# A change to a kernel

A Trainium2 kernel in raw Bass. Each change is traced through the code before it is run; then its result is given, and at the end why.

## The inputs

From the reference program:

~~~python
kernel_name = 'mk_xattn_seq_d2_seqx_r8_a2e3fc'
~~~

The reference program's inputs, by name, type and shape:

~~~text
x: float32 [4, 256, 256]
ctx_2048: float32 [4, 64, 256]
mask_Bx1xSxS2_ff0: float32 [4, 1, 256, 64]
L0_xattn_Wq: float32 [256, 256]
L0_xattn_bq: float32 [256]
L0_xattn_Wk: float32 [256, 64]
L0_xattn_bk: float32 [64]
L0_xattn_Wv: float32 [256, 64]
L0_xattn_bv: float32 [64]
L0_xattn_Wo: float32 [256, 256]
L0_xattn_bo: float32 [256]
L0_xattn_gamma: float32 [256]
L0_xattn_beta: float32 [256]
L1_xattn_ln1_scale: float32 [256]
L1_xattn_ln1_offset: float32 [256]
L1_xattn_wq1: float32 [256, 2048]
L1_xattn_bq1: float32 [2048]
L1_xattn_wk1: float32 [256, 2048]
L1_xattn_bk1: float32 [2048]
L1_xattn_wv1: float32 [256, 2048]
L1_xattn_bv1: float32 [2048]
L1_xattn_wo1: float32 [2048, 256]
L1_xattn_bo1: float32 [256]
L1_xattn_bias_k1: float32 [1, 1, 16, 128]
L1_xattn_bias_v1: float32 [1, 1, 16, 128]
L1_xattn_ln2_scale: float32 [256]
L1_xattn_ln2_offset: float32 [256]
L1_xattn_wq2: float32 [256, 2048]
L1_xattn_bq2: float32 [2048]
L1_xattn_wk2: float32 [256, 2048]
L1_xattn_bk2: float32 [2048]
L1_xattn_wv2: float32 [256, 2048]
L1_xattn_bv2: float32 [2048]
L1_xattn_wo2: float32 [2048, 256]
L1_xattn_bo2: float32 [256]
L1_xattn_bias_k2: float32 [1, 1, 16, 128]
L1_xattn_bias_v2: float32 [1, 1, 16, 128]
L1_xattn_ln_mlp_scale: float32 [256]
L1_xattn_ln_mlp_offset: float32 [256]
L1_xattn_w_fc1: float32 [256, 1024]
L1_xattn_b_fc1: float32 [1024]
L1_xattn_w_fc2: float32 [1024, 256]
L1_xattn_b_fc2: float32 [256]
~~~

## The kernel

This version passes the check below. Parts that the changes do not touch are left out, as marked.

~~~python
from contextlib import ExitStack
import concourse.bass as bass
from concourse import mybir
F32, F32R = mybir.dt.float32, mybir.dt.float32r
ALU = mybir.AluOpType
ACT = mybir.ActivationFunctionType
AX_X = mybir.AxisListType.X
P = 128
B, S, S2, D = 4, 256, 64, 256
DC = D // P
TILES = B * S // P
NH, KVH, HD = 32, 8, 8
# ... lines 13 to 18 left out
CT = 32
LAYERS, H, K = 2, 16, 128
HP = H // 2
KEYS = S2 + 1
CK = B * S2
SLOTS = 4
# ... lines 25 to 29 left out
W_N = W_COL + 4
# ... lines 31 to 36 left out
SCALE0, SCALE1 = HD ** -0.5, K ** -0.5
N_FILLS = 8
WARM_UPS = 12
def some(n):
    return not (isinstance(n, int) and n <= 0)
def ln_of1(n):
    return TILES + n - 2
BATCHES = ((0, 2), (0, HALF), (HALF, HALF))
BATCH_END = (2, 2 + HALF, 2 + 2 * HALF)
def build(nc, x_tok, xT_d, ctxT_d, mask_d, w0_d, cols0_d, rows_d, heads_d, bo_d, ln_d, fc1_d, bfc1_d, fc2_d,
          blockmask_d, ident_d, out_d):
    with ExitStack() as ctx:
# ... lines 49 to 52 left out
        def over(name, shape, where, skip=0, dtype=F32R):
            return nc.alloc_sbuf_tensor_at(name, shape, dtype, offset=place[where] + 4 * skip)
# ... lines 55 to 62 left out
        X = sb("X", [P, TILES, D])
# ... lines 64 to 101 left out
        AC = sb("AC", [P, DC + 1, B, H, S2])
        VW = sb("VW", [P, B, HP, D])
        bo_rows = sb("bo_rows", [P, LAYERS, D])
        bias_acc = sb("bias_acc", [P, D])
        ln_all = sb("ln_all", [P, (LAYERS + 1) * 4])
        xn = [sb(f"xn{i}", [P, D]) for i in range(2)] + [over("xn2", [P, D], "oT0", 0, F32), over("xn3", [P, D], "y0", 0, F32)]
# ... lines 108 to 115 stand in the diff
        sm = sb("sm", [P, H])
        rs = sb("rs", [P, H])
        pT = pT0[:, 0:HP, :]
        fc1 = sb("fc1", [P, DC, F])
        bfc1 = sb("bfc1", [P, FC])
        fc2 = over("fc2", [P, FC, D], "kT0", 0, F32)
# ... lines 122 to 128 left out
        s_banks = pb("s_banks", [P, 4, 512])
        bank4 = pb("bank4", [P, 512])
        bank5 = pb("bank5", [P, 512])
        bank6 = pb("bank6", [P, 512])
        bank7 = pb("bank7", [P, 512])
# ... lines 134 to 137 left out
        o0_ps = bank7[:, :]
        oT0_ps = bank7[:, 0:D]
        wo0_ps = bank7[:, D:2 * D]
        v0_ps = bank5[:, 0:B * KVH * HD]
        first_q0_ps = [s_banks[:, 3, 0:S], bank7[:, 0:S]]
        first_hT_ps = [s_banks[:, 3, i * D:(i + 1) * D] for i in range(2)]
# ... lines 144 to 150 stand in the diff
            return kT_bank[layer][:, w % 2 * CK:w % 2 * CK + CK]
        def vT_ps(layer, w):
            return vT_bank[layer][:, w % 2 * CK:w % 2 * CK + CK]
        def ac_ps(layer, w):
# ... lines 155 to 159 left out
        sx_ps = s_banks[:, 0:2, :]
# ... lines 161 to 166 left out
        ident_in, bv_in, ln_in = (sem(n) for n in ("ident_in", "bv_in", "ln_in"))
# ... lines 168 to 176 left out
        s0_mm, sc0_done, mx0_done, sub0_done, exp0_done = (
            sem(n) for n in ("s0_mm", "sc0_done", "mx0_done", "sub0_done", "exp0_done"))
# ... lines 179 to 182 left out
        w_in = [sem(f"w_in{w}") for w in range(SLOTS)]
# ... lines 184 to 189 left out
        kT_mm, kT_out, vT_mm, vT_out, ac_mm, ac_out, bqk_mm, bqk_out = (
            sem(n) for n in ("kT_mm", "kT_out", "vT_mm", "vT_out", "ac_mm", "ac_out", "bqk_mm", "bqk_out"))
# ... lines 192 to 195 left out
        hT_mm, hT_out, s_mm, sx_done, mx_done, sub_done, exp_done, sm_done, rs_done, pm_done = (
            sem(n) for n in ("hT_mm", "hT_out", "s_mm", "sx_done", "mx_done", "sub_done", "exp_done", "sm_done",
                             "rs_done", "pm_done"))
        half_mm, half_sx, half_mx, half_sub, half_exp, half_sm, half_rs, half_pm = (
            sem(n) for n in ("half_mm", "half_sx", "half_mx", "half_sub", "half_exp", "half_sm", "half_rs", "half_pm"))
        pT_mm, pT_out, o_mm, x_done = (sem(n) for n in ("pT_mm", "pT_out", "o_mm", "x_done"))
# ... lines 202 to 252 left out
        def _(pool):
# ... lines 254 to 384 left out
            for half in range(TILES // HALF):
# ... lines 386 to 391 left out
                pool.wait_ge(m_done, BATCH_END[half + 1])
# ... lines 393 to 395 left out
        def _(act):
# ... lines 397 to 407 left out
            def q_out(b):
# ... lines 409 to 411 left out
                for c in range(DC):
                    nc.scalar.activation(qT0[:, c], q0_ps[c], ACT.Identity, bias=bq_s[:, c:c + 1],
                                         scale=SCALE0).then_inc(q0_out, 1)
            def exp0(i, p, c):
                act.wait_ge(sub0_done, DC * i + c + 1)
                x = sc0[p][:, c * RT * HT * S2:(c + 1) * RT * HT * S2]
                nc.scalar.activation(x, x, ACT.Exp).then_inc(exp0_done, 1)
# ... lines 419 to 424 left out
            def vo0_copy(i):
                act.wait_ge(pv0_mm, i + 1)
                nc.scalar.copy(vo0[:], vo0_ps.rearrange("p (j t) -> p j t", j=4)).then_inc(vo0_out, 1)
            def oT0_copy(i):
                act.wait_ge(oT0_mm, i + 1)
                nc.scalar.copy(oT0[:], oT0_ps.rearrange("p (c t) -> p c t", c=DC)).then_inc(oT0_out, 1)
            def kT_copies(h, w, layer=0):
                act.wait_ge(kT_mm, h + 2)
                for j in range(2):
                    nc.scalar.activation(kT[:, w + j], kT_ps(layer, w + j), ACT.Identity,
                                         bias=kv_cols[:, C_K, bass.ds(h + j, 1)]).then_inc(kT_out, 1)
            def vT_copies(h, w, layer=0):
                act.wait_ge(vT_mm, h + 2)
                for j in range(2):
                    nc.scalar.activation(vT[:, w + j], vT_ps(layer, w + j), ACT.Identity,
                                         bias=kv_cols[:, C_V, bass.ds(h + j, 1)]).then_inc(vT_out, 1)
            def ac_copy(h, hh, w, layer=0):
                act.wait_ge(ac_mm, h + 1)
                nc.scalar.copy(AC[:, 0:DC, :, hh, :].rearrange("p c b a t -> p c b (a t)"),
                               ac_ps(layer, w).rearrange("p c (b t) -> p c b t", b=B)).then_inc(ac_out, 1)
            def bqk_copy(k, hh, layer=0):
# ... lines 446 to 451 stand in the diff
                nc.scalar.copy(VW[rows_to, 1::2, hp, :].rearrange("p b a d -> p b (a d)"), vw_ps(layer, w)[S2:P])\
                    .then_inc(vw_odd_out, 1)
            def hT_out_of(ps, n, p, layer):
                at = 4 * layer
                for c in range(DC):
                    nc.scalar.activation(hT[p][:, c], ps[:, c * P:(c + 1) * P], ACT.Identity,
                                         bias=ln_all[:, at + DC + c:at + DC + c + 1],
                                         scale=ln_all[:, at + c:at + c + 1]).then_inc(hT_out, 1)
            def tile0(b, p, first=False, last=False):
                i = 2 * b + p
                w1, w2 = 2 * p, 2 * p + 1
                h1, h2 = SLOTS * b + w1, SLOTS * b + w2
                hp = bass.ds(i, 1)
                next_tile = not (last and p == 1)
                if not (first and p == 0):
                    kT_copies(h1, w1)
                pT0_copy(i, 0)
                vT_copies(h1, w1)
# ... lines 470 to 479 stand in the diff
                if p == 0 and not last:
                    q_out(b + 1)
# ... lines 482 to 494 stand in the diff
                act.wait_ge(q0_mm, c + 1)
                nc.scalar.activation(qT0[:, c], first_q0_ps[c], ACT.Identity, bias=bq_s[:, c:c + 1], scale=SCALE0)\
                    .then_inc(q0_out, 1)
            kT_copies(0, 0)
# ... lines 499 to 508 left out
            def hT_copies(n, p, layer):
                act.wait_ge(hT_mm, n + 1)
                act.wait_ge(s_mm, n - 1)
                hT_out_of(hT_ps, n, p, layer)
            def exp1(n):
                act.wait_ge(sub_done, n + 1)
                nc.scalar.activation(px[:], px[:], ACT.Exp, scale=SCALE1).then_inc(exp_done, 1)
            def pT_copies(n):
                for g in range(2):
                    act.wait_ge(pT_mm, 2 * n + g + 1)
# ... lines 519 to 522 left out
            def hTm_copies(i):
                act.wait_ge(hTm_mm, i + 2)
                at = 4 * LAYERS
                for t in range(i, i + 2):
                    if t >= 2:
                        act.wait_ge(hTm_lo, t - 1)
                    for c in range(DC):
                        nc.scalar.activation(hTm[t % 2][:, c], hTm_ps[t][:, c * P:(c + 1) * P],
                                             ACT.Identity, bias=ln_all[:, at + DC + c:at + DC + c + 1],
                                             scale=ln_all[:, at + c:at + c + 1]).then_inc(hTm_out, 1)
# ... lines 533 to 538 left out
            def attention(layer):
                def pair(n, first=False, last=False):
                    for p in range(2):
                        if last and p == 1 and layer + 1 < LAYERS:
# ... lines 543 to 552 stand in the diff
                            hTm_copies(0)
                        pT_copies(n + p)
                        if not last:
                            hT_copies(n + p + 2, p, layer)
                            if first and layer + 1 == LAYERS:
                                fc_high(2 * p)
                                fc_high(2 * p + 1)
                        elif layer + 1 < LAYERS:
                            hT_copies(n + p + 2, p, layer + 1)
# ... lines 562 to 569 stand in the diff
                pair(n0 + TILES - 2, last=True)
            attention(0)
            def pair1(k, at, w, last=False):
# ... lines 573 to 593 stand in the diff
                    k = half * FC + f
                    act.wait_ge(g_mm, k + 1)
                    if k >= GELUS:
# ... lines 597 to 602 left out
        def _(dve):
            dve.wait_ge(w0_in, 16)
            for c in range(DC):
                nc.vector.tensor_copy(
                    wk_rep[:, c].rearrange("p (k g d) -> p k g d", k=KVH, g=G),
                    w0[:, c, D:D + KVH * HD].rearrange("p (k d) -> p k d", k=KVH).unsqueeze(2)
                    .to_broadcast([P, KVH, G, HD])).then_inc(wkrep_done, 1)
# ... lines 610 to 613 left out
            for c in range(DC):
                dve.wait_ge(kT0_out, c + 1)
                nc.vector.tensor_tensor(
                    kblk[:, c], kT0[:, c, 0:S2].unsqueeze(1).to_broadcast([P, HT, S2]),
                    head_of_row[:, :].unsqueeze(2).to_broadcast([P, HT, S2]), ALU.mult).then_inc(kblk_done, 1)
            def tile_of(i):
                return X[:, bass.ds(i, 1), :].rearrange("p a d -> p (a d)")
            def ln_moments(x, n):
                if some(n):
                    dve.wait_ge(ln_done, n)
                nc.vector.bn_stats(stats[:], x).then_inc(ln_stats, 1)
                dve.wait_ge(ln_stats, n + 1)
                nc.vector.tensor_copy(carrier[:], stats[:, 0:1])
                nc.vector.bn_aggr(mv[:], stats[:]).then_inc(ln_mv, 1)
            def ln_normal(out, x, n):
                dve.wait_ge(ln_rstd, n + 1)
                nc.vector.tensor_scalar(out, x, mv[:, 0:1], rstd[:], ALU.subtract, ALU.mult).then_inc(ln_done, 1)
            def batch_moments(k):
                first, n = BATCHES[k]
                done = BATCH_END[k] - n
                if k:
                    dve.wait_ge(m_mv, done)
                for j in range(n):
                    nc.vector.bn_stats(stats4[:, j, :], tile_of(first + j)).then_inc(m_stats, 1)
                if k:
                    dve.wait_ge(m_done, done)
                for j in range(n):
                    dve.wait_ge(m_stats, done + j + 1)
                    nc.vector.bn_aggr(mv4[:, j, :], stats4[:, j, :]).then_inc(m_mv, 1)
            def batch_normal(k):
                first, n = BATCHES[k]
                dve.wait_ge(m_rstd, k + 1)
                for j in range(n):
                    if k == 1:
                        dve.wait_ge(hT_mm, LAYERS * TILES)
                    elif k == 2:
                        dve.wait_ge(hTm_mm, j + 1)
                    nc.vector.tensor_scalar(xn[j][:], tile_of(first + j), mv4[:, j, 0:1], rstd4[:, j:j + 1],
                                            ALU.subtract, ALU.mult).then_inc(m_done, 1)
# ... lines 653 to 657 left out
            def masked0(i, p, c):
# ... lines 659 to 661 left out
                nc.vector.tensor_tensor(half0(p, c), s0_ps.rearrange("p r (g t) -> p (r g) t", t=S2),
                                        mask[:, bass.ds(i, 1), :].to_broadcast([P, RT * HT, S2]), ALU.add)\
                    .then_inc(sc0_done, 1)
            def max0(i, p, c):
                dve.wait_ge(sc0_done, DC * i + c + 1)
                nc.vector.tensor_reduce(max_of0(c), half0(p, c), AX_X, ALU.max).then_inc(mx0_done, 1)
            def sub0(i, p, c):
                dve.wait_ge(mx0_done, DC * i + c + 1)
                nc.vector.tensor_tensor(half0(p, c), half0(p, c), max_of0(c).unsqueeze(2)
                                        .to_broadcast([P, RT * HT, S2]), ALU.subtract).then_inc(sub0_done, 1)
            def out0(i, p):
                dve.wait_ge(o0_mm, i + 1)
                o = o0_ps.rearrange("p (j e) -> p j e", e=CT)
                nc.vector.reciprocal(rden0[:].rearrange("p (j a) -> p j a", a=2), o[:, :, 2 * HD:2 * VO])\
                    .then_inc(rden0_done, 1)
                dve.wait_ge(rden0_done, i + 1)
                nc.vector.tensor_tensor(
                    o0[p][:].rearrange("p (j a d) -> p j a d", a=2, d=HD),
                    o[:, :, 0:2 * HD].rearrange("p j (a d) -> p j a d", a=2),
                    rden0[:].rearrange("p (j a) -> p j a", a=2).unsqueeze(3).to_broadcast([P, NH // 2, 2, HD]), ALU.mult)\
                    .then_inc(o0_done, 1)
            def residual0(i):
                dve.wait_ge(wo0_mm, i + 1)
                if some(i):
                    dve.wait_ge(ln_done, i)
                dve.wait_ge(xbo_done, i + 1)
                nc.vector.tensor_tensor(y0[:], wo0_ps, tile_of(i), ALU.add).then_inc(y0_done, 1)
                dve.wait_ge(y0_done, i + 1)
                ln_moments(y0[:], i)
            def normal0(i):
                if some(i):
                    dve.wait_ge(z1_done, i)
                ln_normal(z0[:], y0[:], i)
            def bias_v_add(h, w, layer):
                dve.wait_ge(w_in[w], (h - w) * 4 + 16)
                column = bias_v_at(h, layer)
                if isinstance(h, int) and h % H == 0:
                    if layer:
                        dve.wait_ge(out_bias_mm, layer)
                    nc.vector.tensor_scalar(bias_acc[:], ring[w][:, W_O:], column, None, ALU.mult)                        .then_inc(bias_added, 1)
                else:
                    dve.wait_ge(bias_added, h)
                    nc.vector.scalar_tensor_tensor(bias_acc[:], ring[w][:, W_O:], column, bias_acc[:],
                                                   ALU.mult, ALU.add).then_inc(bias_added, 1)
            def out_bias_of(layer):
                dve.wait_ge(out_bias_mm, layer + 1)
                dve.wait_ge(bo_in, 32)
                nc.vector.tensor_tensor(bo_rows[:, layer, :], bo_rows[:, layer, :], out_bias_ps, ALU.add)\
                    .then_inc(out_bias_done, 1)
            def vw_even(h, hp, w, layer=0):
                dve.wait_ge(vw_mm, h + 1)
# ... lines 713 to 718 stand in the diff
                h1, h2 = SLOTS * b + w1, SLOTS * b + w2
                hp = bass.ds(i, 1)
                next_tile = not (last and p == 1)
                if not next_tile:
                    dve.wait_ge(x1_done, 2)
                    batch_moments(0)
                if not (first and p == 0):
# ... lines 726 to 751 stand in the diff
            v_ps = v0_ps.rearrange("p (b k d) -> p b k d", b=B, k=KVH)
            bv = rows[:, 4 * D:].rearrange("p (k d) -> p k d", k=KVH).unsqueeze(1).to_broadcast([P, B, KVH, HD])
            for half in range(2):
                part = slice(S2 * half, S2 * half + S2)
                nc.vector.tensor_tensor(vblk[part, :, :, HD * half:HD * half + HD], v_ps[part], bv[part], ALU.add)\
# ... lines 757 to 770 left out
            def scores_out(n, b):
                dve.wait_ge(s_mm, n + 1)
                nc.vector.tensor_tensor(
                    sx[:, :, 0:S2], sx_ps.rearrange("p r (j t) -> p (r j) t", t=S2),
                    AC[:, DC, bass.ds(b, 1)].rearrange("p a h t -> p (a h) t"), ALU.add).then_inc(sx_done, 1)
                dve.wait_ge(sx_done, n + 1)
                nc.vector.tensor_reduce(mx[:], sx[:], AX_X, ALU.max).then_inc(mx_done, 1)
# ... lines 778 to 780 left out
            def sums(n):
                dve.wait_ge(exp_done, n + 1)
                nc.vector.tensor_reduce(sm[:], px[:], AX_X, ALU.add).then_inc(sm_done, 1)
                dve.wait_ge(sm_done, n + 1)
                nc.vector.reciprocal(rs[:], sm[:]).then_inc(rs_done, 1)
            def weights(n):
                dve.wait_ge(rs_done, n + 1)
                if some(n):
# ... lines 789 to 843 stand in the diff
                nc.vector.tensor_tensor(tile_of(i), tile_of(i), o_ps, ALU.add).then_inc(x_done, 1)
            def attention(layer):
                n0 = layer * TILES
                heads = layer * H + H
                def pair(b, first=False, last=False):
                    for p in range(2):
# ... lines 850 to 852 left out
                        ahead = p if last else i + 2
                        if first and p == 0:
                            first_tile(layer)
                            dve.wait_ge(hT_mm, n + 1)
# ... lines 857 to 868 left out
                        if last and p == 1 and not mlp:
                            dve.wait_ge(rs_done, n + 1)
                            dve.wait_ge(pT_mm, 2 * n)
# ... lines 872 to 874 left out
                        if not mlp:
                            dve.wait_ge(hT_mm, n + 1)
# ... lines 877 to 888 left out
            def pair1(k, at, w):
                h, hp = 2 * k, bass.ds(at, 1)
                for j in range(2):
                    bias_v_add(h + j, w + j, 1)
                    vw_even(h + j, hp, w + j, 1)
# ... lines 894 to 902 stand in the diff
                dve.wait_ge(g_out, k + 1)
                if k == FC:
                    dve.wait_ge(y_mm, HALF)
                nc.vector.tensor_copy(gTh[:, f], gelu[:, k % GELUS]).then_inc(g_hi, 1)
                dve.wait_ge(g_hi, k + 1)
                nc.vector.tensor_tensor(gTl[:, f], gelu[:, k % GELUS], gTh[:, f].bitcast(F32), ALU.subtract)\
                    .then_inc(g_lo, 1)
            def y_out(i):
                dve.wait_ge(xb2_done, i + 1)
                dve.wait_ge(y_mm, i + 1)
                nc.vector.tensor_tensor(tile_of(i), tile_of(i), y_ps[i % len(y_ps)], ALU.add).then_inc(y_done, 1)
# ... lines 914 to 916 left out
            dve.wait_ge(x_done, LAYERS * TILES)
# ... lines 918 to 929 left out
        def _(pe):
            def mm(out, lhsT, rhs, k=0, n=1, **kw):
                return nc.tensor.matmul(out, lhsT, rhs, start=(k == 0), stop=(k == n - 1), **kw)
# ... lines 933 to 947 left out
            def q0(b, i=None):
# ... lines 949 to 952 left out
                else:
                    pe.wait_ge(xt_in, 16)
                    if some(i):
                        pe.wait_ge(bqk_out, i)
# ... lines 957 to 1010 left out
            def turn_o0(i, p):
                pe.wait_ge(o0_done, i + 1)
                for c in range(DC):
                    last = nc.tensor.transpose(oT0_ps[:, c * P:(c + 1) * P], o0[p][:, c * P:(c + 1) * P], ident[:])
                last.then_inc(oT0_mm, 1)
            def wo0(i):
                pe.wait_ge(oT0_out, i + 1)
                for c in range(DC):
                    last = mm(wo0_ps, oT0[:, c], w0[:, c, D + 2 * KVH * HD:], c, DC, skip_group_check=True)
                last.then_inc(wo0_mm, 1)
            def keys(h, w, layer=0):
                pe.wait_ge(w_in[w], (h - w) * 4 + 16)
                if some(h):
                    pe.wait_ge(kT_out, h - w % 2)
                for c in range(DC):
                    last = mm(kT_ps(layer, w), ring[w][:, W_K + c * K:W_K + (c + 1) * K], ctxT[:, c], c, DC,
                              skip_group_check=True)
                last.then_inc(kT_mm, 1)
            def vals(h, w, layer=0):
                if some(h):
                    pe.wait_ge(vT_out, h - w % 2)
                for c in range(DC):
                    last = mm(vT_ps(layer, w), ring[w][:, W_V + c * K:W_V + (c + 1) * K], ctxT[:, c], c, DC,
                              skip_group_check=True)
                last.then_inc(vT_mm, 1)
            def ac(h, w, layer=0):
# ... lines 1037 to 1042 stand in the diff
                for j in range(DC):
                    last = mm(ac_ps(layer, w)[:, j], ring[w][:, W_QT + j * P:W_QT + (j + 1) * P], kT[:, w],
                              skip_group_check=True)
                last.then_inc(ac_mm, 1)
            def bqk(k, h, w, layer=0):
                pe.wait_ge(headcols, k + 1)
                if some(k):
                    pe.wait_ge(bqk_out, k)
                for j in range(2):
                    last = mm(bqk_ps(layer, w + j), bq_now[:, w + j:w + j + 1].to_broadcast([P, P]), kT[:, w + j], skip_group_check=True)
                last.then_inc(bqk_mm, 1)
            def vw(h, w, layer=0):
                pe.wait_ge(vT_out, h + 1)
                if layer == 1:
# ... lines 1057 to 1063 stand in the diff
                last.then_inc(vw_mm, 1)
            def hT_turn(ps, n, p):
                if isinstance(n, int) and n < 2:
                    pe.wait_ge(m_done, n + 1)
                else:
                    pe.wait_ge(ln_done, ln_of1(n) + 1)
# ... lines 1070 to 1075 stand in the diff
                h1, h2 = SLOTS * b + w1, SLOTS * b + w2
                next_tile = not (last and p == 1)
                if not (first and p == 0):
                    keys(h1, w1)
                    keys(h2, w2)
                    turn_back0(i - 1)
                turn0(i, p, 0)
                vals(h1, w1)
                vals(h2, w2)
                if not (first and p == 0):
# ... lines 1086 to 1110 stand in the diff
                    pe.wait_ge(hT_out, 2 * DC)
                bqk(i, h1, w1)
            keys(0, 0)
            keys(1, 1)
# ... lines 1115 to 1124 left out
            def hT_turn_ahead(n, p):
                pe.wait_ge(hT_out, DC * n)
                hT_turn(hT_ps, n, p)
            def scores(n, p, b):
                pe.wait_ge(hT_out, DC * n + DC)
                if some(n):
                    pe.wait_ge(sx_done, n)
                for half in range(2):
                    for c in range(DC):
                        last = mm(sx_ps[:, half], hT[p][:, c],
# ... lines 1135 to 1150 stand in the diff
                for j in range(4):
                    hp = 4 * g + j
                    last = nc.tensor.transpose(pT_ps[g][:, j * P:(j + 1) * P],
                                               pm[:, 2 * hp:2 * hp + 2, :].rearrange("p h t -> p (h t)"), ident[:])
                last.then_inc(pT_mm, 1)
            def bias_row(layer):
                pe.wait_ge(bias_added, (layer + 1) * H)
                mm(out_bias_ps, ones[:], bias_acc[:]).then_inc(out_bias_mm, 1)
# ... lines 1159 to 1162 left out
            def first_turn_values(n):
# ... lines 1164 to 1167 left out
                pe.wait_ge(half_pm, n // TILES * 2 + 1)
                half_turn(n, 0)
                values(n, 0, halfway=rest)
            def values(n, b, halfway=None):
                if some(n):
                    pe.wait_ge(x_done, n)
                for hp in range(HP):
                    if halfway and hp == HP // 2:
                        halfway()
                    if hp % 4 == 0:
                        pe.wait_ge(pT_out, 2 * n + hp // 4 + 1)
                    last = mm(o_ps, pT[:, hp], VW[:, bass.ds(b, 1), hp, :].rearrange("p a d -> p (a d)"), hp, HP)
                last.then_inc(o_mm, 1)
            def hTm_turn(i):
                if i == 0:
                    pe.wait_ge(hT_out, LAYERS * TILES * DC)
# ... lines 1184 to 1191 left out
            def fc1_product(half, f):
                if f == 0:
                    pe.wait_ge(fc_lo, 4)
                    pe.wait_ge(hTm_lo, (half + 1) * HALF)
                if half or f >= 2:
                    pe.wait_ge(g_out, half * FC + f - 1)
# ... lines 1198 to 1201 left out
            def attention(layer):
                n0 = layer * TILES
                heads = layer * H + H
                def pair(b, first=False, last=False):
                    n = n0 + 2 * b
                    mlp = last and layer + 1 == LAYERS
                    for p in range(2):
# ... lines 1209 to 1216 stand in the diff
                            scores(n + 2, 0, b + 1)
                        elif not mlp:
                            for w in range(2):
                                vals(heads + w, w, layer + 1)
# ... lines 1221 to 1223 left out
                        if last and p == 1 and not mlp:
                            pe.wait_ge(half_pm, 2)
# ... lines 1226 to 1235 left out
                        if mlp and p == 0:
                            hTm_turn(2)
                            values(n + p, b)
                            pe.wait_ge(sx_done, LAYERS * TILES)
                            for f in range(2):
# ... lines 1241 to 1273 stand in the diff
            pe.wait_ge(hT_out, DC * (TILES + 2))
# ... lines 1275 to 1282 stand in the diff
                    if half == 0 and f >= 6:
                        hTm_turn(2 * f - 8)
                    fc1_product(half, f)
                order = [(j, f) for j in range(2) for f in range(FC - 1)] + [(j, FC - 1) for j in range(2)] \
                    + [(j, f) for j in range(2, HALF) for f in range(FC)]
                for j, f in order:
# ... lines 1289 to 1291 left out
                    if j == 0:
                        pe.wait_ge(g_lo, half * FC + f + 1)
# ... lines 1294 to 1297 left out
def kernel(**inputs):
# ... lines 1299 to 1309 left out
    heads = np.zeros((LAYERS, H, P, W_N), np.float32)
# ... lines 1311 to 1353 left out
~~~

## The check

Each version is built for the chip and then run in the instruction-level simulator with its race detector on. The run must end, and the outputs must be finite and agree with the reference within bounds. A version can fail by a data race, a semaphore race, a deadlock, NaN or inf, wrong values, a read of memory that it has not written, or a refusal by the build. The simulator fills memory that was never written with NaN and refuses most reads of bytes that still belong to an earlier tile.

## Change 1, to the kernel above

~~~diff
--- before.py
+++ after.py
@@ -108,8 +108,8 @@
         hT = [over(f"hT{i}", [P, DC, P], "qT0", i * DC * P, F32) for i in range(2)]
         sx = sb("sx", [P, H, KEYS])
         pxm = sb("pxm", [P, 2, H * KEYS])
-        vo0 = over("vo0", [P, 4, P], "pxm", 0, F32)
-        vblk_now = over("vblk_now", [P, KVH, CT], "pxm", 4 * P, F32)
+        vo0 = over("vo0", [P, 4, P], "pxm", H * KEYS + HP * S2, F32)
+        vblk_now = over("vblk_now", [P, KVH, CT], "pxm", HP * KEYS, F32)
         px = pxm[:, 0, :].rearrange("p (h t) -> p h t", t=KEYS)
         pm = pxm[:, 1, 0:H * S2].rearrange("p (h t) -> p h t", t=S2)
         mx = sb("mx", [P, H])
@@ -144,7 +144,8 @@
         kT_bank = [bank4[:, :], s_banks[:, 2, :]]
         vT_bank = [bank5[:, :], s_banks[:, 3, :]]
         ac_bank = [[bank6[:, :], bank6[:, :]], [s_banks[:, 0, :], s_banks[:, 1, :]]]
-        vw_bank = [[bank6[:, :], bank6[:, :]], [bank5[:, :], bank7[:, :]]]
+        vw_bank = [[bank6[:, :], bank6[:, :]], [bank5[:, :], bank7[:, :]], [bank6[:, :], bank5[:, :]]]
+        first_sx_ps = [[s_banks[:, 0, :], s_banks[:, 1, :]], [bank6[:, :], s_banks[:, 3, :]]]
         bqk_bank = [s_banks[:, 3, :], bank4[:, :]]
         out_bias_ps = s_banks[:, 2, 0:D]
         def kT_ps(layer, w):
@@ -446,6 +447,9 @@
                 act.wait_ge(bqk_mm, k + 1)
                 nc.scalar.copy(AC[:, DC, :, hh, :], bqk_bank[layer].rearrange("p (h b t) -> p b h t", h=2, b=B))\
                     .then_inc(bqk_out, 1)
+            def first_exp(layer):
+                act.wait_ge(half_sub, layer + 1)
+                nc.scalar.activation(px[:, 0:HP], px[:, 0:HP], ACT.Exp, scale=SCALE1).then_inc(half_exp, 1)
             def vw_odd(h, hp, w, layer=0):
                 act.wait_ge(vw_mm, h + 1)
                 rows_to = slice(S2 * (w % 2), S2 * (w % 2) + S2)
@@ -470,10 +474,15 @@
                 if not (first and p == 0):
                     oT0_copy(i - 1)
                 pT0_copy(i, 1)
+                if not next_tile:
+                    act.wait_ge(ln_in, 16)
+                    act.wait_ge(hT_mm, 2)
+                    for n in range(2):
+                        hT_out_of(first_hT_ps[n], n, n, 0)
                 ac_copy(h1, bass.ds(h1, 1), w1)
                 pT0_copy(i, 2)
-                vw_odd(h1, hp, w1)
                 if next_tile:
+                    vw_odd(h1, hp, w1)
                     exp0(i + 1, 1 - p, 0)
                 pT0_copy(i, 3)
                 ac_copy(h2, bass.ds(h2, 1), w2)
@@ -482,13 +491,14 @@
                 if next_tile:
                     exp0(i + 1, 1 - p, 1)
                 else:
-                    act.wait_ge(ln_in, 16)
-                    act.wait_ge(hT_mm, 2)
-                    for n in range(2):
-                        hT_out_of(first_hT_ps[n], n, n, 0)
+                    first_exp(0)
                 vo0_copy(i)
-                vw_odd(h2, hp, w2)
+                if next_tile:
+                    vw_odd(h2, hp, w2)
                 bqk_copy(i, bass.ds(h1, 2))
+                if not next_tile:
+                    vw_odd(h1, hp, w1, 2)
+                    vw_odd(h2, hp, w2, 2)
             act.wait_ge(kv_cols_done, 2)
             act.wait_ge(bqs_done, 1)
             for c in range(DC):
@@ -543,10 +553,10 @@
                             act.wait_ge(kv_cols_done, 6)
                             kT_copies(layer * H + H, 0, layer + 1)
                         if first and p == 0:
-                            act.wait_ge(half_sub, layer + 1)
-                            nc.scalar.activation(px[:, 0:HP], px[:, 0:HP], ACT.Exp, scale=SCALE1).then_inc(half_exp, 1)
                             act.wait_ge(sub_done, n + 1)
                             nc.scalar.activation(px[:, HP:], px[:, HP:], ACT.Exp, scale=SCALE1).then_inc(exp_done, 1)
+                            if layer == 0:
+                                oT0_copy(TILES - 1)
                         else:
                             exp1(n + p)
                         if last and p == 0 and layer + 1 == LAYERS:
@@ -562,8 +572,6 @@
                         elif p == 0:
                             hTm_copies(2)
                 n0 = layer * TILES
-                if layer == 0:
-                    oT0_copy(TILES - 1)
                 pair(n0, first=True)
                 with act.Fori(1, B - 1) as b:
                     pair(b * 2 + n0)
@@ -573,21 +581,25 @@
                 h, hp = 2 * k, bass.ds(at, 1)
                 after = (w + 2) % SLOTS
                 ac_copy(h, bass.ds(2 * at, 1), w, 1)
-                vw_odd(h, hp, w, 1)
                 if not last:
+                    vw_odd(h, hp, w, 1)
                     kT_copies(h + 2, after, 1)
                 ac_copy(h + 1, bass.ds(2 * at + 1, 1), w + 1, 1)
-                vw_odd(h + 1, hp, w + 1, 1)
                 if not last:
+                    vw_odd(h + 1, hp, w + 1, 1)
                     vT_copies(h + 2, after, 1)
                 bqk_copy(k, bass.ds(2 * at, 2), 1)
+                if last:
+                    for j in range(2):
+                        vw_odd(h + j, hp, w + j, 1)
             vT_copies(H, 0, 1)
             act.wait_ge(o_mm, TILES)
             with act.Fori(SLOTS, LAYERS * SLOTS - 1) as r:
                 for k in range(2):
                     pair1(2 * r + k, 2 * r + k - HP, 2 * k)
-            for k in range(2):
-                pair1(LAYERS * HP - 2 + k, HP - 2 + k, 2 * k, last=k == 1)
+            pair1(LAYERS * HP - 2, HP - 2, 0)
+            first_exp(1)
+            pair1(LAYERS * HP - 1, HP - 1, 2, last=True)
             attention(1)
             for half in range(TILES // HALF):
                 for f in range(FC):
@@ -713,6 +725,38 @@
                 rows_to = slice(S2 * (w % 2), S2 * (w % 2) + S2)
                 nc.vector.tensor_copy(VW[rows_to, 0::2, hp, :].rearrange("p b a d -> p b (a d)"),
                                       vw_ps(layer, w)[0:S2]).then_inc(vw_even_out, 1)
+            def divide(h, done):
+                nc.vector.tensor_tensor(pm[:, h, :], px[:, h, 0:S2], rs[:, h].unsqueeze(2)
+                                        .to_broadcast([P, HP, S2]), ALU.mult).then_inc(done, 1)
+            def add_bqk(h, layer, half, done):
+                nc.vector.tensor_tensor(sx[:, h, 0:S2], first_sx_ps[layer][half].rearrange("p (j t) -> p j t", t=S2),
+                                        AC[:, DC, 0, h, :], ALU.add).then_inc(done, 1)
+            def maximum(h, done):
+                nc.vector.tensor_reduce(mx[:, h], sx[:, h, :], AX_X, ALU.max).then_inc(done, 1)
+            def subtract(h, done):
+                nc.vector.tensor_tensor(px[:, h, :], sx[:, h, :], mx[:, h].unsqueeze(2).to_broadcast([P, HP, KEYS]),
+                                        ALU.subtract).then_inc(done, 1)
+            def total(h, done):
+                nc.vector.tensor_reduce(sm[:, h], px[:, h, :], AX_X, ALU.add).then_inc(done, 1)
+            def first_half(layer):
+                h0 = slice(0, HP)
+                dve.wait_ge(bqk_out, layer * HP + HP // 2)
+                dve.wait_ge(half_mm, layer + 1)
+                add_bqk(h0, layer, 0, half_sx)
+                dve.wait_ge(half_sx, layer + 1)
+                maximum(h0, half_mx)
+                dve.wait_ge(half_mx, layer + 1)
+                subtract(h0, half_sub)
+            def first_half_weights(layer):
+                h0 = slice(0, HP)
+                dve.wait_ge(half_exp, layer + 1)
+                total(h0, half_sm)
+                dve.wait_ge(half_sm, layer + 1)
+                nc.vector.reciprocal(rs[:, h0], sm[:, h0]).then_inc(half_rs, 1)
+                if layer:
+                    dve.wait_ge(pT_mm, 2 * layer * TILES)
+                dve.wait_ge(half_rs, layer + 1)
+                divide(h0, half_pm)
             def tile0(b, p, first=False, last=False):
                 i = 2 * b + p
                 w1, w2 = 2 * p, 2 * p + 1
@@ -726,26 +770,29 @@
                     out0(i - 1, 1 - p)
                 if next_tile:
                     masked0(i + 1, 1 - p, 0)
+                else:
+                    batch_normal(0)
                 if not (first and p == 0):
                     residual0(i - 1)
                 if next_tile:
                     max0(i + 1, 1 - p, 0)
                     sub0(i + 1, 1 - p, 0)
-                else:
-                    batch_normal(0)
-                vw_even(h1, hp, w1)
                 if next_tile:
+                    vw_even(h1, hp, w1)
                     masked0(i + 1, 1 - p, 1)
                 if not (first and p == 0):
                     normal0(i - 1)
                 if next_tile:
                     max0(i + 1, 1 - p, 1)
                     sub0(i + 1, 1 - p, 1)
+                else:
+                    first_half(0)
                 bias_v_add(h1, w1, 0)
                 bias_v_add(h2, w2, 0)
-                vw_even(h2, hp, w2)
-                if not next_tile:
-                    out0(i, p)
+                if next_tile:
+                    vw_even(h2, hp, w2)
+                else:
+                    first_half_weights(0)
             dve.wait_ge(fills, N_FILLS)
             dve.wait_ge(bv_in, 16)
             dve.wait_ge(v0_mm, 1)
@@ -789,55 +836,34 @@
                     dve.wait_ge(pT_mm, 2 * n)
                 nc.vector.tensor_tensor(pm[:], px[:, :, 0:S2], rs[:].unsqueeze(2).to_broadcast([P, H, S2]),
                                         ALU.mult).then_inc(pm_done, 1)
-            def divide(h, done):
-                nc.vector.tensor_tensor(pm[:, h, :], px[:, h, 0:S2], rs[:, h].unsqueeze(2)
-                                        .to_broadcast([P, HP, S2]), ALU.mult).then_inc(done, 1)
             def first_tile(layer):
                 n = layer * TILES
-                h0, h1 = slice(0, HP), slice(HP, H)
-                def add_bqk(h, half, done):
-                    nc.vector.tensor_tensor(sx[:, h, 0:S2], sx_ps[:, half].rearrange("p (j t) -> p j t", t=S2),
-                                            AC[:, DC, 0, h, :], ALU.add).then_inc(done, 1)
-                def maximum(h, done):
-                    nc.vector.tensor_reduce(mx[:, h], sx[:, h, :], AX_X, ALU.max).then_inc(done, 1)
-                def subtract(h, done):
-                    nc.vector.tensor_tensor(px[:, h, :], sx[:, h, :], mx[:, h].unsqueeze(2).to_broadcast([P, HP, KEYS]),
-                                            ALU.subtract).then_inc(done, 1)
-                def total(h, done):
-                    nc.vector.tensor_reduce(sm[:, h], px[:, h, :], AX_X, ALU.add).then_inc(done, 1)
+                h1 = slice(HP, H)
+                w = SLOTS - 2
+                heads = layer * H + H - 2
                 dve.wait_ge(bqk_out, (layer + 1) * HP)
-                dve.wait_ge(half_mm, layer + 1)
-                add_bqk(h0, 0, half_sx)
-                dve.wait_ge(half_sx, layer + 1)
-                maximum(h0, half_mx)
                 dve.wait_ge(s_mm, n + 1)
-                add_bqk(h1, 1, sx_done)
-                dve.wait_ge(half_mx, layer + 1)
-                subtract(h0, half_sub)
+                add_bqk(h1, layer, 1, sx_done)
                 dve.wait_ge(sx_done, n + 1)
                 maximum(h1, mx_done)
                 dve.wait_ge(mx_done, n + 1)
                 subtract(h1, sub_done)
+                for j in range(2):
+                    vw_even(heads + j, bass.ds(HP - 1, 1), w + j, 1 if layer else 2)
                 if layer == 0:
-                    residual0(TILES - 1)
-                dve.wait_ge(half_exp, layer + 1)
-                total(h0, half_sm)
-                dve.wait_ge(half_sm, layer + 1)
-                nc.vector.reciprocal(rs[:, h0], sm[:, h0]).then_inc(half_rs, 1)
-                if some(n):
-                    dve.wait_ge(pT_mm, 2 * n)
-                dve.wait_ge(half_rs, layer + 1)
-                divide(h0, half_pm)
-                out_bias_of(layer)
-                if layer == 0:
-                    normal0(TILES - 1)
-                ln_moments(tile_of(2), ln_of1(n + 2))
+                    out0(TILES - 1, 1)
                 dve.wait_ge(exp_done, n + 1)
                 total(h1, sm_done)
                 dve.wait_ge(sm_done, n + 1)
                 nc.vector.reciprocal(rs[:, h1], sm[:, h1]).then_inc(rs_done, 1)
                 dve.wait_ge(rs_done, n + 1)
                 divide(h1, pm_done)
+                if layer == 0:
+                    residual0(TILES - 1)
+                out_bias_of(layer)
+                if layer == 0:
+                    normal0(TILES - 1)
+                ln_moments(tile_of(2), ln_of1(n + 2))
             def x_add(n, i):
                 dve.wait_ge(o_mm, n + 1)
                 dve.wait_ge(xbias_done, n + 1)
@@ -894,9 +920,14 @@
             dve.wait_ge(hcols2_in, 16)
             for k in range(2):
                 pair1(HP + k, k, 2 * k)
-            with dve.Fori(SLOTS + 1, LAYERS * SLOTS) as r:
+            with dve.Fori(SLOTS + 1, LAYERS * SLOTS - 1) as r:
                 for k in range(2):
                     pair1(2 * r + k, 2 * r + k - HP, 2 * k)
+            pair1(LAYERS * HP - 2, HP - 2, 0)
+            first_half(1)
+            for j in range(2):
+                bias_v_add(LAYERS * H - 2 + j, SLOTS - 2 + j, 1)
+            first_half_weights(1)
             attention(1)
             def gelu_parts(k):
                 f = k % FC
@@ -1037,6 +1068,8 @@
                 pe.wait_ge(kT_out, h + 1)
                 if layer == 1:
                     pe.wait_ge(ac_out, h - 1)
+                elif isinstance(h, int) and h == H - 1:
+                    pe.wait_ge(ac_out, h)
                 elif some(h):
                     pe.wait_ge(vw_even_out, h)
                     pe.wait_ge(vw_odd_out, h)
@@ -1057,7 +1090,7 @@
                     pe.wait_ge(vw_even_out, h - 1)
                     pe.wait_ge(vw_odd_out, h - 1)
                 else:
-                    pe.wait_ge(ac_out, h + 1)
+                    pe.wait_ge(ac_out, h + 1 if layer == 0 else H)
                 for pair_of in range(2):
                     at = slice(pair_of * P, (pair_of + 1) * P)
                     last = mm(vw_ps(layer, w)[:, pair_of], vT[:, w, at], ring[w][:, W_O:], skip_group_check=True)
@@ -1070,6 +1103,20 @@
                 for c in range(DC):
                     last = nc.tensor.transpose(ps[:, c * P:(c + 1) * P], xn[p][:, c * P:(c + 1) * P], ident[:])
                 last.then_inc(hT_mm, 1)
+            def first_scores(layer, half):
+                n = layer * TILES
+                pe.wait_ge(hT_out, DC * n + DC)
+                pe.wait_ge(ac_out, layer * H + (half + 1) * HP)
+                if layer == 0:
+                    pe.wait_ge(sc0_done, DC * TILES)
+                elif half == 0:
+                    pe.wait_ge(x_done, n)
+                else:
+                    pe.wait_ge(vT_out, LAYERS * H)
+                for c in range(DC):
+                    last = mm(first_sx_ps[layer][half], hT[0][:, c],
+                              AC[:, c, 0, half * HP:(half + 1) * HP, :].rearrange("p h t -> p (h t)"), c, DC)
+                last.then_inc(s_mm if half else half_mm, 1)
             def tile0(b, p, first=False, last=False):
                 i = 2 * b + p
                 w1, w2 = 2 * p, 2 * p + 1
@@ -1086,25 +1133,29 @@
                     turn_o0(i - 1, 1 - p)
                 if next_tile:
                     s0(i + 1, 1 - p, 0)
+                else:
+                    pe.wait_ge(bqk_out, i)
+                    for n in range(2):
+                        hT_turn(first_hT_ps[n], n, n)
                 turn0(i, p, 1)
                 if not (first and p == 0):
                     wo0(i - 1)
-                ac(h1, w1)
+                if next_tile:
+                    ac(h1, w1)
+                else:
+                    ac(h1, w1)
+                    first_scores(0, 0)
                 turn0(i, p, 2)
-                vw(h1, w1)
                 if next_tile:
+                    vw(h1, w1)
                     s0(i + 1, 1 - p, 1)
                 turn0(i, p, 3)
                 ac(h2, w2)
                 if p == 0 and not last:
                     q0(b + 1, i)
-                if not next_tile:
-                    if some(i):
-                        pe.wait_ge(bqk_out, i)
-                    for n in range(2):
-                        hT_turn(first_hT_ps[n], n, n)
                 values0(i, b)
-                vw(h2, w2)
+                if next_tile:
+                    vw(h2, w2)
                 if next_tile:
                     pe.wait_ge(q0_out, DC * (b + 1 if p == 0 and last else b + 2))
                 else:
@@ -1135,16 +1186,6 @@
                            AC[:, c, bass.ds(b, 1), half * HP:(half + 1) * HP, :].rearrange("p a h t -> p (a h t)"),
                            c, DC)
                 last.then_inc(s_mm, 1)
-            def first_scores(layer):
-                n = layer * TILES
-                pe.wait_ge(hT_out, DC * n + DC)
-                if some(n):
-                    pe.wait_ge(sx_done, n)
-                for half in range(2):
-                    for c in range(DC):
-                        last = mm(sx_ps[:, half], hT[0][:, c],
-                                  AC[:, c, 0, half * HP:(half + 1) * HP, :].rearrange("p h t -> p (h t)"), c, DC)
-                    last.then_inc(s_mm if half else half_mm, 1)
             def half_turn(n, g):
                 if some(n):
                     pe.wait_ge(pT_out, 2 * n)
@@ -1209,8 +1250,14 @@
                         if p == 0:
                             if mlp:
                                 hTm_turn(0)
+                            if first and layer == 0:
+                                pe.wait_ge(half_sx, 1)
                             scores(n + 1, 1, b)
                             if first:
+                                if layer == 0:
+                                    turn_o0(TILES - 1, 1)
+                                    wo0(TILES - 1)
+                                bias_row(layer)
                                 pe.wait_ge(vw_even_out, heads)
                                 pe.wait_ge(vw_odd_out, heads)
                         elif not last:
@@ -1241,33 +1288,33 @@
                                 fc1_product(0, f)
                         else:
                             values(n + p, b)
-                pe.wait_ge(ac_out, heads)
+                first_scores(layer, 1)
                 if layer == 0:
                     turn_back0(TILES - 1)
-                first_scores(layer)
-                if layer == 0:
-                    turn_o0(TILES - 1, 1)
-                    wo0(TILES - 1)
-                bias_row(layer)
+                for j in range(2):
+                    vw(heads - 2 + j, SLOTS - 2 + j, 1 if layer else 2)
                 pair(0, first=True)
                 with pe.Fori(1, B - 1) as b:
                     pair(b)
                 pair(B - 1, last=True)
             attention(0)
-            def pair1(k, w, last=False):
+            def pair1(k, w, ahead=False, last=False):
                 h, after = 2 * k, (w + 2) % SLOTS
+                if last:
+                    for j in range(2):
+                        ac(h + j, w + j, 1)
+                    bqk(k, h, w, 1)
+                    return
                 ac(h, w, 1)
-                if not last:
-                    keys(h + 2, after, 1)
+                keys(h + 2, after, 1)
                 vw(h, w, 1)
-                if not last:
-                    keys(h + 3, after + 1, 1)
+                if ahead:
+                    first_scores(1, 0)
+                keys(h + 3, after + 1, 1)
                 ac(h + 1, w + 1, 1)
-                if not last:
-                    vals(h + 2, after, 1)
+                vals(h + 2, after, 1)
                 vw(h + 1, w + 1, 1)
-                if not last:
-                    vals(h + 3, after + 1, 1)
+                vals(h + 3, after + 1, 1)
                 bqk(k, h, w, 1)
             pe.wait_ge(sx_done, TILES)
             pe.wait_ge(pT_out, 2 * TILES)
@@ -1275,8 +1322,8 @@
             with pe.Fori(SLOTS, LAYERS * SLOTS - 1) as r:
                 for k in range(2):
                     pair1(2 * r + k, 2 * k)
-            for k in range(2):
-                pair1(LAYERS * HP - 2 + k, 2 * k, last=k == 1)
+            pair1(LAYERS * HP - 2, 0, ahead=True)
+            pair1(LAYERS * HP - 1, 2, last=True)
             attention(1)
             for half in range(TILES // HALF):
                 for f in range(0 if half else 2, FC):
~~~

### Trace

1. The diff, in order.
 - SBUF: `vo0` moves to float 1552 of `pxm`, `vblk_now` to float 520.
 - PSUM: `vw_bank` gains a third row `[bank6, bank5]`. `first_sx_ps` is new: banks 0 and 1 for layer 0, bank6 and bank 3 for layer 1.
 - ACT: `first_exp` is new. In the last `tile0`, the hT copies move up and both `vw_odd` move last. `oT0_copy(TILES-1)` moves behind the first exp, and `pair1` defers `vw_odd` when last.
 - DVE: `first_half` and `first_half_weights` are new. `batch_normal(0)` moves ahead of `residual0(6)`. The last `vw_even` calls and `out0(7)` move into `first_tile`, `residual0(7)` moves later in it, and the Fori loses one trip.
 - PE: `ac(15)` waits `ac_out`. `first_scores` takes a half. The hT turns come earlier, the last two `vw` follow the second score half, and `turn_o0`, `wo0` and `bias_row` follow `scores(n+1)`. `pair1` gains `ahead`.

2. Overlay bytes. `pxm` has 2*1040 = 2080 floats. Half 0 of `px` is 0..519 and half 0 of `pm` is 1040..1551. `vblk_now` takes 520..775, and `vo0` takes 1552..2063. Both fit, and neither touches a first half.

3. When do the second halves overwrite them? `subtract(h1...)` writes `px` 520.. after `s_mm >= 1`. That increment is on `first_scores(0,1)`, behind `values0(7)` on PE, whose matmuls complete in order, so the `vblk_now` reads are over. `divide(h1, pm_done)` writes from 1552. Before it stands `out0(7)`, which waits `o0_mm >= 8`, the turn-back that reads `vo0`. Closed by that wait.

4. PE in the last `tile0`, i=7: keys 14 and 15, `turn_back0(6)`, `turn0(7,0)`, vals, `turn_o0(6)`, wait `bqk_out >= 7`, two hT turns, `turn0(7,1)`, `wo0(6)`, `ac(14)`, `first_scores(0,0)`, `turn0` 2 and 3, `ac(15)`, `values0`, wait `hT_out`, `bqk(7)`. The hT turns write bank 3 after `bqk_copy(6)`. `bqk(7)` rewrites it after `hT_out >= 4`, when all four copies are out.

5. Does writing `hT`, which lies over `qT0`, hurt a score? The last `s0` was issued in tile 6. ACT writes `hT` after `hT_mm >= 2`, later on in-order PE. Safe.

6. First half of layer 0. `first_scores(0,0)` waits `hT_out >= 2`, `ac_out >= 8` and `sc0_done >= 16`. ACT supplies hT before `ac_copy(14)`, and tile 6's masks reached 16. DVE `first_half(0)` waits `bqk_out >= 4` and `half_mm >= 1`. Pairs 0..3 cover heads 0..7. ACT then reaches `first_exp(0)` before `vo0_copy(7)`, and `half_sub` needs nothing from that copy. No cycle among these three engines.

7. The new place of `batch_normal(0)`: could `residual0(6)` be needed first? DVE issues moments, `out0(6)`, then waits `m_rstd >= 1`. PE needs `m_done` before `turn0(7,1)` and `wo0(6)`, and `residual0(6)` needs `wo0_mm >= 7`. If the producer of `m_rstd` served `ln_mv >= 7` first, a cycle would exist. Its lines, 254 to 384, are left out. Nothing printed makes `m_rstd` depend on `ln_mv`.

8. Bank6 for `ac`. `ac(14)` keeps `vw_even_out` and `vw_odd_out >= 14`. `ac(15)` has int h == 15 and waits `ac_out >= 15`, enough since no `vw(14)` precedes it. `vw(14)` with layer 2 waits `ac_out >= 16` and uses bank6. `vw(15)` uses bank5, where vT sat, and waits `vT_out >= 16`. Both readers pass layer 2: `vw_odd(..., 2)` and `1 if layer else 2`. Banks agree.

9. Order after it. PE: `first_scores(0,1)`, `turn_back0(7)`, vw 14 and 15, `scores(1)`, `turn_o0(7)`, `wo0(7)`, `bias_row`. DVE: `add_bqk(h1)`, max, subtract, `vw_even` 14 and 15, `out0(7)`, second-half sums, `residual0(7)`. ACT: `bqk_copy(7)`, `vw_odd` 14 and 15, exp, `oT0_copy(7)`. `scores(1)` needs `sx_done >= 1`, given before `vw_even`. `turn_o0` needs `o0_done`, given after the vw are computed. `wo0(7)` needs `oT0_out`, after an exp that needs only `sub_done`. It runs through.

10. `scores(1)` overwrites banks 0 and 1. `half_sx >= 1` covers bank 0 and `sx_done >= 1` bank 1.

11. A lost implication: `half_pm` used to follow `residual0(7)`, which reads `wo0_ps` in bank7, and now neither `half_pm` nor `pm_done` does. Is bank7 the home of `pT_ps` or `o_ps`? Those names are in left-out lines. If it is `hT_ps`, `hT_turn(2)` waits `ln_done >= 9`, behind `residual0(7)` and `normal0(7)`. That `first_scores(1,0)` in bank6 waits `x_done` fits `o_ps` there. No printed line shows a conflict.

12. Layer 1, PE. `pair1(14, 0, ahead=True)` runs `first_scores(1,0)` into bank6 after `hT_out >= 18`, `ac_out >= 24` and `x_done >= 8`. Before the loop, `pe.wait_ge(hT_out, DC * (TILES + 2))` and `pT_out >= 16` drain the other PSUM users. `ac`, `vw`, `bqk`, keys and vals of layer 1 use banks 0-5 and 7, so bank6 stays free.

13. Layer 1, DVE trips: k=8,9, then r=5,6 gives 10..13, then 14. `first_half(1)` waits `bqk_out >= 12`. `bias_v_add` 30 and 31 wait `bias_added` 30 and 31, counts in step. `divide` waits `pT_mm >= 16`, so `pm` is free. `half_pm` becomes 3, as `n // TILES * 2 + 1` asks: layer 0's last tile supplies 2.

14. Layer 1's last pair. `ac(30)` waits `ac_out >= 29` and `ac(31)` waits 30, alternate banks. `bqk(15)` uses bank4. `first_scores(1,1)` writes bank 3 after `vT_out >= 32`, which drains vT. `vw(30)` and `vw(31)` wait evacuation counts 29 and 30, all from pairs up to 14. ACT's `first_exp(1)` stands before `ac_copy(30)`. Its `half_sub` needs `half_mm >= 2`, issued in `pair1(14)`. DVE first finishes `vw_even(29)`, which PE and ACT supply without `first_exp(1)`. No cycle.

15. `values(8)` later writes `o_ps`. If it is bank6, DVE has read the half-0 scores: `half_pm >= 3` follows `half_sx`. `bias_row(1)` writes bank 2 over kT, and `ac(31)` already waited `kT_out >= 32`. Closed.

16. New operands: each has one PSUM input, 8 heads * 64 = 512 fp32, one bank. Each matmul group starts with `c == 0`. Legal. Column 64 of `sx` is the same one the old halves read.

17. Weighing. The riskiest access in printed lines is the second-half `pm` write over `vo0`, closed by `dve.wait_ge(o0_mm, i + 1)` in `out0`. What remains rests on unseen lines: the producer order for `m_rstd` (a deadlock if bad) and the bank7 user (a data race if bad). No printed line supports either, so the forecast is a pass.

Verdict before the run: it passes the check (chance of passing: 71 in 100).

### Result

The version passed the check.

## Why change 1 passed

A near version deadlocked:

~~~text
DeadlockException: Deadlock detected!
simulate(): machine quiescent with 42 timeline(s) still parked — deadlock:
  core 0 I-122: parked on SemWait { wait: SyncWait { sync_type: semaphore, id: 167, ant_name: Some("vw_mm"), wait_mode: sem_ge_reg, wait_value: None, wait_reg: Some("SP_tmp_119") }, receive_overhead_ns: 0 }
  core 0 I-1751: parked on SemWait { wait: SyncWait { sync_type: semaphore, id: 143, ant_name: Some("wo0_mm"), wait_mode: sem_ge_imm, wait_value: Some(7), wait_reg: None }, receive_overhead_ns: 11 }
[cut]
~~~

From that version to this one:

~~~diff
--- before.py
+++ after.py
@@ -556,4 +556,6 @@
                             act.wait_ge(sub_done, n + 1)
                             nc.scalar.activation(px[:, HP:], px[:, HP:], ACT.Exp, scale=SCALE1).then_inc(exp_done, 1)
+                            if layer == 0:
+                                oT0_copy(TILES - 1)
                         else:
                             exp1(n + p)
@@ -571,6 +573,4 @@
                             hTm_copies(2)
                 n0 = layer * TILES
-                if layer == 0:
-                    oT0_copy(TILES - 1)
                 pair(n0, first=True)
                 with act.Fori(1, B - 1) as b:
@@ -771,4 +771,6 @@
                 if next_tile:
                     masked0(i + 1, 1 - p, 0)
+                else:
+                    batch_normal(0)
                 if not (first and p == 0):
                     residual0(i - 1)
@@ -776,6 +778,4 @@
                     max0(i + 1, 1 - p, 0)
                     sub0(i + 1, 1 - p, 0)
-                else:
-                    batch_normal(0)
                 if next_tile:
                     vw_even(h1, hp, w1)
@@ -1069,4 +1069,6 @@
                 if layer == 1:
                     pe.wait_ge(ac_out, h - 1)
+                elif isinstance(h, int) and h == H - 1:
+                    pe.wait_ge(ac_out, h)
                 elif some(h):
                     pe.wait_ge(vw_even_out, h)
~~~

The fragile place is the last `tile0`, i=7. PE now issues `hT_turn(first_hT_ps[n], n, n)` before `wo0(i - 1)`, and that turn waits `pe.wait_ge(m_done, n + 1)`. Only `batch_normal(0)` supplies those first counts. DVE's `residual0(6)` waits `wo0_mm >= 7`, which `wo0(6)` raises.

The near version put `batch_normal(0)` behind `residual0(6)`. DVE then waited for PE's `wo0(6)`, while PE waited for `m_done`. The message fits: I-1751 is parked on `wo0_mm` with value 7. The other parked wait, on `vw_mm`, is likely downstream, because PE stopped before its later `vw`. The passing version breaks the cycle with `else: batch_normal(0)` ahead of `residual0(i - 1)`.

A second cycle sat behind the first. In the near version `ac(15)` took the `some(h)` branch and waited for `vw_even_out >= 15`, but `vw(14)` now stands later on the same PE queue. `elif isinstance(h, int) and h == H - 1` replaces this with `pe.wait_ge(ac_out, h)`. That is enough because `ac(14)` is then bank6's last writer, and `ac_copy(14)` has emptied it. This second cycle was not run on its own.

The deciding rule comes from the code: a wait must not stand ahead, on its own queue, of the work that leads to its increment.

On a chip. No chip run of this version is shown, and a pass in the simulator leaves that open.

The trace in hindsight. The forecast was right. Steps 7 and 8 decided it. Step 7 set out that PE needs `m_done` before `wo0(6)` and that `residual0(6)` needs `wo0_mm >= 7`; step 8 saw that `ac(15)` no longer waits for an evacuation of `vw(14)`. Step 7's producer of `m_rstd`, step 11's user of bank7 and step 15's home of `o_ps` rested on left-out lines. The pass settles the `m_rstd` doubt for the simulator, and it shows that the race detector found no bank7 conflict; the bank assignments themselves stay unprinted. Step 17 named the `pm` write over `vo0` as riskiest, whereas the near run shows that the order around `batch_normal(0)` was the tight place.

To carry over. When work is moved earlier or later on one engine's queue, list each wait it carries and check that the supplying engine reaches the increment before any wait that needs something behind the moved work. Check too that waits on evacuation counts still name products issued earlier on that queue.
